# A change to a kernel

A Trainium2 kernel in Tile for eight cores. Each change is traced through the code before it is run; then its result is given, and at the end why.

## The inputs

From the reference program:

~~~python
kernel_name = 'mk_adj_resnorm_d2_adj_r2_2b12ed'
_drawn_inputs = setup_float32
def setup_float32(seed: int=0):
    np.random.seed(seed)
    _w = jnp.asarray
    def _rec_inputs():
        import jax
        import jax.numpy as jnp
        _gk = jax.random.key(0)
        x = -0.000929 + 1 * jax.random.normal(jax.random.fold_in(_gk, 1), (2048, 128), jnp.float32)
        _w = (1.0 + jnp.arange(2048, dtype=jnp.float32)) ** (-0.5)
        _w = _w / _w.mean()
        _pij = jnp.clip(0.000976562 * _w[:, None] * _w[None, :], 0.0, 1.0)
        _a = jax.random.uniform(jax.random.fold_in(_gk, 2), (2048, 2048)) < _pij
        _a = jnp.logical_or(_a, jnp.eye(2048, dtype=bool))
        _af = _a.astype(jnp.float32)
        _af = _af * jax.random.uniform(jax.random.fold_in(_gk, 3), (2048, 2048), jnp.float32, 0.05, 1)
        adj = _af
        return (x, adj)
    x, adj = _rec_inputs()
    def _L0_gnn_setup():
        import jax, jax.numpy as jnp
        import numpy as np
        N = 4096
        D = 128
        key = jax.random.key(0)
        kx, ka, kw1, kw2 = jax.random.split(key, 4)
        x = jax.random.normal(kx, (N, D), dtype=jnp.float32)
        A = jax.random.uniform(ka, (N, N), dtype=jnp.float32)
        s = 0.05
        W1 = jax.random.normal(kw1, (D, D), dtype=jnp.float32) * s
        b1 = jnp.zeros((D,), dtype=jnp.float32)
        W2 = jax.random.normal(kw2, (D, D), dtype=jnp.float32) * s
        b2 = jnp.zeros((D,), dtype=jnp.float32)
        return {'x': x, 'A': A, 'W1': W1, 'b1': b1, 'W2': W2, 'b2': b2}
    _L0_gnn_all = _L0_gnn_setup()
    _L0_gnn_in = {k: v for k, v in _L0_gnn_all.items() if k in ('W1', 'b1', 'W2', 'b2')}
    del _L0_gnn_all
    def _L1_gnn_setup():
        import jax, jax.numpy as jnp
        import numpy as np
        N = 4096
        F_IN = 128
        FILTERS = 128
        EDGE_PROB = 0.004
        key = jax.random.key(0)
        k_x, k_a, k_w1, k_w2, k_w3 = jax.random.split(key, 5)
        x = jax.random.normal(k_x, (N, F_IN), dtype=jnp.float32)
        A = (jax.random.uniform(k_a, (N, N)) < EDGE_PROB).astype(jnp.float32)
        scale = 1.0 / np.sqrt(F_IN)
        W1 = jax.random.normal(k_w1, (F_IN, FILTERS), dtype=jnp.float32) * scale
        W2 = jax.random.normal(k_w2, (F_IN, FILTERS), dtype=jnp.float32) * scale
        W3 = jax.random.normal(k_w3, (F_IN, FILTERS), dtype=jnp.float32) * scale
        return {'x': x, 'A': A, 'W1': W1, 'W2': W2, 'W3': W3}
    _L1_gnn_all = _L1_gnn_setup()
    _L1_gnn_in = {k: v for k, v in _L1_gnn_all.items() if k in ('W1', 'W2', 'W3')}
    del _L1_gnn_all
    return {'x': x, 'adj': adj, 'L0_gnn_W1': _L0_gnn_in['W1'], 'L0_gnn_b1': _L0_gnn_in['b1'], 'L0_gnn_W2': _L0_gnn_in['W2'], 'L0_gnn_b2': _L0_gnn_in['b2'], 'L1_gnn_W1': _L1_gnn_in['W1'], 'L1_gnn_W2': _L1_gnn_in['W2'], 'L1_gnn_W3': _L1_gnn_in['W3']}
def setup_float32(seed=0):
    import zlib
    import numpy as np
    out = dict(_drawn_inputs(seed))
    spreads = {'L0_gnn_b1': (0.0, 0.1), 'L0_gnn_b2': (0.0, 0.1)}
    factors = {}
    for name, (base, spread) in spreads.items():
        noise = np.random.default_rng([zlib.crc32(name.encode()), seed]).standard_normal(out[name].shape)
        drawn = base * np.exp(spread * noise) if base else spread * noise
        out[name] = jnp.asarray(drawn.astype(out[name].dtype))
    for name, factor in factors.items():
        out[name] = (out[name] * factor).astype(out[name].dtype)
    return out
def setup_inputs():
    return {k: jnp.asarray(v).astype(jnp.bfloat16) for k, v in setup_float32(0).items()}
~~~

## The kernel

This version passes the check below.

~~~python
import concourse.bass as bass
from concourse import mybir
from concourse.masks import make_identity
BF = mybir.dt.bfloat16
F32 = mybir.dt.float32
ACT = mybir.ActivationFunctionType
ALU = mybir.AluOpType
ENG = mybir.EngineType
GROUPS = [list(range(8))]
P = 128
F = 128
H = 64
def input_shard_spec():
    return {}
def kernel(tc, ins, outs):
    nc = tc.nc
    x, adj, out = ins["x"], ins["adj"], outs[0]
    a_src = adj[:, :].rearrange("(t p r) j -> t p r j", t=2, r=8)
    x_src = x[:, :].rearrange("(t p r) f -> t p r f", t=2, r=8)
    o_dst = out[:, :].rearrange("(t p r) f -> t p r f", t=2, r=8)
    with (
        tc.sbuf_pool(name="const", bufs=1) as cp,
        tc.sbuf_pool(name="work", bufs=1) as wp,
        tc.psum_pool(name="ptr", bufs=2) as ptr,
        tc.psum_pool(name="pmm", bufs=1) as pmm,
    ):
        every = {}
        mine = {}
        for t in range(2):
            for n in ("h", "o"):
                every[n, t] = wp.tile([P, 8, F], BF, name=f"ev_{n}{t}")
                mine[n, t] = wp.tile([P, F], BF, name=f"mi_{n}{t}")
            for n in ("u", "t", "v"):
                for h in range(2):
                    every[n, t, h] = wp.tile([P, 8, H], BF, name=f"ev_{n}{t}{h}")
                    if n == "u":
                        continue
                    mine[n, t, h] = wp.tile([P, H], BF, name=f"mi_{n}{t}{h}")
        with (
            tc.collective(replica_groups=GROUPS, shared_outs=[e[:] for e in every.values()], sems=len(every)) as cc,
            tc.manual_schedule(engines={ENG.PE, ENG.DVE, ENG.Activation, ENG.SP, ENG.Pool}),
        ):
            sem = dict(zip(every, cc.sems))
            junk = cp.tile([P, 512], BF, name="junk")
            nc.vector.memset(junk[:], 0.0)
            epst = {}
            for e in (1e-5, 9e-5):
                epst[e] = cp.tile([P, 1], F32, name=f"eps{len(epst)}")
                nc.vector.memset(epst[e][:], e)
            jact = cp.tile([P, 1], F32, name="jact")
            bank_no = [0]
            def bank(i, name, cols=F):
                bank_no[0] += 1
                return pmm.tile([P, cols], F32, name=f"{name}_{bank_no[0]}", tag=f"bank{i}")
            def warm(n, cols=128, i=5):
                jps = bank(i, "jps", cols)
                for _ in range(n):
                    nc.tensor.matmul(jps[:], junk[:, :P], junk[:, :cols], start=True, stop=True)
            xs = [cp.tile([P, 8, F], BF, name=f"xs{c}") for c in range(2)]
            anat = {(t, c): cp.tile([P, 1024], BF, name=f"anat{t}{c}") for t in range(2) for c in range(2)}
            w = {n: cp.tile([F, F], BF, name=f"w{n}") for n in (1, 2)}
            bcol = {n: cp.tile([P, 1], BF, name=f"bcol{n}") for n in (1, 2)}
            wl = cp.tile([P, 3, F], BF, name="wl")
            xown = cp.tile([P, 2, F], BF, name="xown")
            nc.scalar.dma_start(out=xs[0][:], in_=x_src[0])
            nc.scalar.activation(jact[:], epst[1e-5][:], ACT.Sqrt)
            pid = nc.sync.partition_id()
            def load_a(t, c, lo=0, hi=P):
                src = a_src[t, lo:hi, bass.ds(pid, 1), c * 1024:(c + 1) * 1024].squeeze(1)
                nc.sync.dma_start(out=anat[t, c][lo:hi, :], in_=src)
            load_a(0, 0)
            load_a(0, 1)
            nc.sync.dma_start(out=xs[1][:], in_=x_src[1])
            load_a(1, 0)
            load_a(1, 1)
            for n in (1, 2):
                nc.sync.dma_start(out=w[n][:], in_=ins[f"L0_gnn_W{n}"][:, :])
                nc.sync.dma_start(out=bcol[n][:], in_=ins[f"L0_gnn_b{n}"][:].unsqueeze(1))
            for i in range(3):
                nc.sync.dma_start(out=wl[:, i, :], in_=ins[f"L1_gnn_W{3 - i}"][:, :])
            x_own = x[:, :].rearrange("(t p r) f -> p t r f", t=2, r=8)[:, :, bass.ds(pid, 1), :].squeeze(2)
            nc.sync.dma_start(out=xown[:], in_=x_own)
            ident = cp.tile([P, P], BF, name="ident")
            make_identity(nc, ident[:])
            wc = cp.tile([P, 4, F], BF, name="wc")
            cmat = wc[:, 0, :]
            nc.vector.tensor_scalar_add(cmat, ident[:], -1.0 / F)
            ident3 = cp.tile([P, P], BF, name="ident3")
            nc.vector.tensor_scalar_mul(ident3[:], ident[:], 3.0)
            warm(7, 512)
            at = {(t, c): cp.tile([P, 8, P], BF, name=f"at{t}{c}") for t in range(2) for c in range(2)}
            turn = [0]
            def transposes(t, c, cuts=((0, 4), (4, 8))):
                for n, (lo, hi) in enumerate(cuts):
                    i = turn[0] % 4
                    turn[0] += 1
                    pool, tag = (ptr, "pt") if i % 2 == 0 else (pmm, f"bank{4 + i // 2}")
                    pt = pool.tile([P, hi - lo, P], BF, name=f"pt{turn[0]}", tag=tag)
                    for r in range(lo, hi):
                        blk = anat[t, c][:].rearrange("p (j r) -> p r j", r=8)[:, r, :]
                        nc.tensor.transpose(pt[:, r - lo, :], blk, ident[:])
                    dst = at[t, c][:, lo:hi, :]
                    if n % 2 == 0:
                        nc.vector.tensor_copy(dst, pt[:])
                    else:
                        nc.scalar.copy(dst, pt[:])
            acc = {}
            def part(v, t, c, lo=0, hi=8):
                for r in range(lo, hi):
                    nc.tensor.matmul(acc[t][:], v[:, r, :], at[t, c][:, r, :], start=c == 0 and r == 0, stop=c == 1 and r == 7)
            def to_sb(eng, src, name):
                d = wp.tile([P, F], BF, name=name)
                (nc.vector.tensor_copy if eng == "v" else nc.scalar.copy)(d[:], src)
                return d
            def send(*key, src=None):
                src = mine[key][:] if src is None else src
                inc = cc.remote_dma_broadcast_einops(every[key][:], src, remote_sem=sem[key], repeat="R p f -> S p R f")
                cc.wait_inc(sem[key], inc, acquire=[every[key][:]])
            def relu_b(eng, src, n, name):
                d = wp.tile([P, P], BF, name=name)
                if eng == "v":
                    nc.vector.tensor_scalar(d[:], src, bf[n][:], 0.0, op0=ALU.add, op1=ALU.max)
                else:
                    nc.scalar.activation(d[:], src, ACT.Relu, bias=bf[n][:])
                return d
            bf = {n: cp.tile([P, 1], F32, name=f"bf{n}") for n in (1, 2)}
            for t in range(2):
                acc[t] = bank(t, "acc")
            transposes(0, 0)
            transposes(0, 1)
            part(xs[0], 0, 0)
            part(xs[1], 0, 1)
            transposes(1, 0)
            ax0 = to_sb("a", acc[0][:], "ax0")
            part(xs[0], 1, 0, 0, 4)
            transposes(1, 1, ((0, 3), (3, 5), (5, 8)))
            part(xs[0], 1, 0, 4, 8)
            nc.gpsimd.tensor_copy(bf[1][:], bcol[1][:])
            nc.gpsimd.tensor_copy(bf[2][:], bcol[2][:])
            def lin1(t, ax):
                hp = bank(2 + t, "hp")
                nc.tensor.matmul(hp[:], w[1][:], ax[:], start=True, stop=True)
                return hp
            def lin2(t, hT):
                gp = bank(2 + t, "gp")
                nc.tensor.matmul(gp[:], hT[:], w[2][:], start=True, stop=True)
                nc.scalar.copy(mine["h", t][:], gp[:])
                send("h", t)
            wsum = cp.tile([P, 3], F32, name="wsum")
            nc.vector.tensor_reduce(wsum[:], wl[:], axis=mybir.AxisListType.X, op=ALU.add)
            nc.gpsimd.tensor_scalar_mul(wsum[:], wsum[:], 1.0 / F)
            wr = cp.tile([P, 3, F], BF, name="wr")
            nc.gpsimd.tensor_tensor(wr[:], wl[:], wsum[:].unsqueeze(2).to_broadcast([P, 3, F]), op=ALU.subtract)
            hp0 = lin1(0, ax0)
            hT0 = relu_b("a", hp0[:], 1, "hT0")
            part(xs[1], 1, 1)
            ax1 = to_sb("v", acc[1][:], "ax1")
            lin2(0, hT0)
            hp1 = lin1(1, ax1)
            hT1 = relu_b("v", hp1[:], 1, "hT1")
            pt = ptr.tile([P, 2, P], BF, name="ptx", tag="pt")
            xT = cp.tile([P, 2, P], BF, name="xT")
            for t in range(2):
                nc.tensor.transpose(pt[:, t, :], xown[:, t, :], ident[:])
            warm(6, i=1)
            lin2(1, hT1)
            nc.scalar.copy(xT[:], pt[:])
            wps = bank(4, "wps", 3 * F)
            nc.tensor.matmul(wps[:], cmat, wr[:], start=True, stop=True)
            warm(10, i=1)
            nc.vector.tensor_copy(wc[:, 1:4, :], wps[:].rearrange("p (j f) -> p j f", j=3))
            for t in range(2):
                acc[t] = bank(t, "acc")
            big = {(t, q): bank(4 + t - 2 * q, "big", 2 * F) for t in range(2) for q in range(2)}
            def project(t, q, lhs, first):
                nc.tensor.matmul(big[t, q][:], lhs, wc[:, 2 * q:2 * q + 2, :], start=first, stop=not first)
            for t in range(2):
                for q in range(2):
                    project(t, q, xT[:, t, :], True)
            part(every["h", 0], 0, 0)
            part(every["h", 0], 1, 0)
            part(every["h", 1], 0, 1)
            rT0 = relu_b("v", acc[0][:], 2, "rT0")
            part(every["h", 1], 1, 1)
            rT1 = relu_b("v", acc[1][:], 2, "rT1")
            project(0, 0, rT0[:], False)
            project(1, 0, rT1[:], False)
            project(0, 1, rT0[:], False)
            project(1, 1, rT1[:], False)
            warm(12, i=1)
            y = {t: wp.tile([P, F], BF, name=f"y{t}") for t in range(2)}
            mu = {t: wp.tile([P, F], BF, name=f"mu{t}") for t in range(2)}
            side = {t: wp.tile([P, 2, F], F32, name=f"side{t}") for t in range(2)}
            sq = wp.tile([P, F], F32, name="sq")
            ss = {}
            def rsqrt(name, src, eps):
                a = wp.tile([P, 1], F32, name=f"ss{name}")
                sd = wp.tile([P, 1], F32, name=f"sd{name}")
                rs = wp.tile([P, 1], F32, name=f"rs{name}")
                nc.scalar.activation(sq[:], src, ACT.Square, accum_out=a[:])
                nc.scalar.activation(sd[:], a[:], ACT.Sqrt, scale=1.0 / F, bias=epst[eps][:])
                nc.vector.reciprocal(rs[:], sd[:])
                return rs
            rs = {}
            for t in range(2):
                rs[t] = rsqrt(f"y{t}", big[t, 0][:, 0:F], 1e-5)
                nc.vector.tensor_scalar_mul(mu[t][:], big[t, 0][:, F:2 * F], rs[t][:])
            for h in range(2):
                for t in range(2):
                    send("u", t, h, src=mu[t][:, h * H:(h + 1) * H])
            for t in range(2):
                nc.scalar.mul(y[t][:], big[t, 0][:, 0:F], rs[t][:])
            for t in range(2):
                nc.vector.tensor_scalar_mul(side[t][:], big[t, 1][:].rearrange("p (j f) -> p j f", j=2), rs[t][:])
            zp = {t: ptr.tile([P, F], F32, name=f"zp{t}", tag="pt") for t in range(2)}
            for t in range(2):
                nc.tensor.matmul(zp[t][:], ident3[:], y[t][:], start=True, stop=False)
            warm(8, i=1)
            def rows(out_ap, src, t, c, h, start, stop):
                for r in range(8):
                    nc.tensor.matmul(out_ap, at[t, c][:, r, :], every[src, c, h][:, r, :], start=start and r == 0, stop=stop and r == 7)
            def step(src, dst, j, order):
                ps = {}
                for h, t, c in order:
                    if c == 0:
                        ps[h, t] = bank(2 * h + t, "st", H)
                    rows(ps[h, t][:], src, t, c, h, c == 0, c == 1)
                    if c == 1:
                        nc.vector.tensor_tensor(mine[dst, t, h][:], ps[h, t][:], side[t][:, j, h * H:(h + 1) * H], op=ALU.add)
                        send(dst, t, h)
            step("u", "t", 0, ((0, 0, 0), (0, 0, 1), (0, 1, 0), (0, 1, 1), (1, 0, 0), (1, 0, 1), (1, 1, 0), (1, 1, 1)))
            step("t", "v", 1, ((0, 0, 0), (0, 1, 0), (0, 0, 1), (0, 1, 1), (1, 0, 0), (1, 0, 1), (1, 1, 0), (1, 1, 1)))
            for h, t, c in ((0, 0, 0), (0, 1, 0), (0, 0, 1), (0, 1, 1), (1, 0, 0), (1, 0, 1), (1, 1, 0), (1, 1, 1)):
                rows(zp[t][:, h * H:(h + 1) * H], "v", t, c, h, False, c == 1 and h == 1)
            rz = rsqrt("z0", zp[0][:], 9e-5)
            nc.vector.tensor_scalar_mul(mine["o", 0][:], zp[0][:], rz[:])
            send("o", 0)
            rz = rsqrt("z1", zp[1][:], 9e-5)
            nc.vector.tensor_scalar_mul(mine["o", 1][:], zp[1][:], rz[:])
            send("o", 1)
            for t in range(2):
                nc.sync.dma_start(out=o_dst[t], in_=every["o", t][:])
~~~

## The check

Each version is built for the chip and then run in the instruction-level simulator with its race detector on. The run must end, and the outputs must be finite and agree with the reference within bounds. A version can fail by a data race, a semaphore race, a deadlock, NaN or inf, wrong values, a read of memory that it has not written, or a refusal by the build. The simulator fills memory that was never written with NaN and refuses most reads of bytes that still belong to an earlier tile. Tile gives a tile its slot at its first write; tiles of one tag take their slots in the order in which the code first writes them, while other ready work may be reordered; a deadlock over slots is found when the kernel is built.

## Change 1, to the kernel above

~~~diff
--- before.py
+++ after.py
@@ -1,5 +1,6 @@
 import concourse.bass as bass
 from concourse import mybir
+from concourse.libnrt import PhysicalAddress, get_dma_mask_from_physical, logical_to_physical_core_id
 from concourse.masks import make_identity
 BF = mybir.dt.bfloat16
 F32 = mybir.dt.float32
@@ -56,6 +57,8 @@
                 jps = bank(i, "jps", cols)
                 for _ in range(n):
                     nc.tensor.matmul(jps[:], junk[:, :P], junk[:, :cols], start=True, stop=True)
+            for t in range(2):
+                nc.vector.memset(every["o", t][:], 0.0)
             xs = [cp.tile([P, 8, F], BF, name=f"xs{c}") for c in range(2)]
             anat = {(t, c): cp.tile([P, 1024], BF, name=f"anat{t}{c}") for t in range(2) for c in range(2)}
             w = {n: cp.tile([F, F], BF, name=f"w{n}") for n in (1, 2)}
@@ -232,11 +235,21 @@
             step("t", "v", 1, ((0, 0, 0), (0, 1, 0), (0, 0, 1), (0, 1, 1), (1, 0, 0), (1, 0, 1), (1, 1, 0), (1, 1, 1)))
             for h, t, c in ((0, 0, 0), (0, 1, 0), (0, 0, 1), (0, 1, 1), (1, 0, 0), (1, 0, 1), (1, 1, 0), (1, 1, 1)):
                 rows(zp[t][:, h * H:(h + 1) * H], "v", t, c, h, False, c == 1 and h == 1)
-            rz = rsqrt("z0", zp[0][:], 9e-5)
-            nc.vector.tensor_scalar_mul(mine["o", 0][:], zp[0][:], rz[:])
-            send("o", 0)
-            rz = rsqrt("z1", zp[1][:], 9e-5)
-            nc.vector.tensor_scalar_mul(mine["o", 1][:], zp[1][:], rz[:])
-            send("o", 1)
+            for t in range(2):
+                rz = rsqrt(f"z{t}", zp[t][:], 9e-5)
+                nc.vector.tensor_scalar_mul(mine["o", t][:], zp[t][:], rz[:])
+            for arm in tc.SwitchCoreId([ENG.Pool]):
+                first = arm.logical - arm.logical % 8
+                phys = [logical_to_physical_core_id(first + r, arm.node_id_4, trn_type="TRN2") for r in range(8)]
+                masks = [get_dma_mask_from_physical(p, phys[0]) for p in phys]
+                rank = arm.logical % 8
+                dst = PhysicalAddress.from_phys(phys[0], node_id=arm.node_id_4)
+                for t in range(2):
+                    cc.remote_dma(
+                        every["o", t][:, rank, :], mine["o", t][:], remote_sem=sem["o", t],
+                        pid=dst.pnc, routing_id=dst.rid, dma_engine_mask=masks[rank],
+                    )
+                    if rank == 0:
+                        cc.wait_inc(sem["o", t], sum(m.bit_count() for m in masks), acquire=[every["o", t][:]])
             for t in range(2):
                 nc.sync.dma_start(out=o_dst[t], in_=every["o", t][:])
~~~

### Trace

1. The diff, in order.
- Import: `PhysicalAddress`, `get_dma_mask_from_physical`, `logical_to_physical_core_id`.
- After `warm` is defined: a DVE `memset` to 0.0 of `every["o", t]`, two tiles of `[P, 8, F]` BF.
- Tail, normalisation: two separate blocks become one loop over t using `rsqrt(f"z{t}", ...)`, `zp[t]`, `mine["o", t]`.
- Tail, transport: the two `send("o", t)` calls, each with a broadcast and a `cc.wait_inc`, are removed. In their place stands `tc.SwitchCoreId([ENG.Pool])`, with `cc.remote_dma` to one destination and a `cc.wait_inc` under `if rank == 0`.
- The last two `nc.sync.dma_start(out=o_dst[t], in_=every["o", t][:])` lines are unchanged and stay outside the switch.

2. Does the memset fit and is it legal? VectorE writes SBUF, BF, 8 × 128 × 2 = 2048 bytes per partition for each t. The tiles already existed, so no space is added. Each memset covers all eight r slots, so no byte of either tile is unwritten afterwards. This closes.

3. Can the early memset collide with a late remote write into the same tile on rank 0? Rank 0 executes both memsets on DVE before `nc.vector.tensor_tensor(mine[dst, t, h][:], ...)` for the t and v stages. The Trainium skill's PSUM page gives VectorE a strict FIFO queue. A peer k issues its "o" write after its `zp` products, which read `every["v", c, h]`. That tile includes rank 0's share, sent after rank 0's DVE produced it, and `send` waits on `sem[key]` with an acquire of the tile. The chain is memset, rank 0's later DVE result, rank 0's send, peer's wait, peer's matmul, peer's norm, peer's remote write. The memset is ordered before it, for r = 0, 4 and 7 alike.

4. Is the normalisation loop sound? Trip t = 0 reads `zp[0]`, writes `sq`, `ssz0`, `sdz0`, `rsz0`, then `mine["o", 0]`. Trip t = 1 uses `z1` names and reuses `sq`, which is a write after a write on ScalarE only. Names match the old ones. The `zp` banks get no new writer: the last matmul on each is h = 1, c = 1, r = 7. The Square then reads PSUM on ACT and the multiply reads it on DVE, in dependency through `rs`. The values of `mine["o", t]` are unchanged.

5. Remote transfers, by rank. With `first = 0`, `phys` has eight entries and `dst` is built from `phys[0]` in every arm.
- Rank 0: writes `every["o", 0][:, 0, :]` on core 0, waits, then does t = 1 and waits.
- Rank 4: writes slice 4 of core 0's tile for t = 0 and t = 1, no wait.
- Rank 7: writes slice 7, no wait.
Source and destination are both `[P, F]` BF. The eight slices are disjoint, and their order agrees with `o_dst`, whose r index is the rank. Core 0 thus receives all 8 × 128 rows per t.

6. Do the counts agree? The wait expects the sum over `masks` of `bit_count()`. Each sender r passes `masks[r]` and signals `sem["o", t]` once for that t, so the eight contributions are the summands if each engine of the mask posts +1. The Trainium skill's DMA page states the participating-engine +1 scheme for ordinary DMAs; the exact increment of `remote_dma` is in code not printed. Separate semaphores for t = 0 and t = 1 mean neither can fill the other's count. On cores 1 to 7 `sem["o", t]` receives nothing and is not waited on.

7. Can the rank 0 wait block for ever? Rank 0 sends its own t = 0 share before waiting, and peers send both shares without waiting on rank 0's "o". Nothing a peer needs for these sends comes after that wait. No cycle.

8. Is the SP read on core 0 ordered after the arrivals? The `acquire=[every["o", t][:]]` sits in the Pool switch, and the `dma_start` reading that tile comes after it in the code. How an acquire inside an arm is carried to SP is builder behaviour outside the printed lines; the dependency through the tile is declared. No race follows from the lines.

9. What does SP read on cores 1 to 7? The only printed writer of `every["o", t]` on such a core is the memset: every `remote_dma` has `pid=dst.pnc` and `routing_id=dst.rid` of `phys[0]`. A core's own arm, say rank 4, does not write its own `every["o", t]` either, since its slice goes to core 0. So at the end core 4 holds 0.0 in all eight slices of both t.

10. What reaches DRAM? `nc.sync.dma_start(out=o_dst[t], in_=every["o", t][:])` runs unconditionally. Core 0 writes 2 × 128 × 8 = 2048 correct rows. Cores 1 to 7 each write 2048 rows of zeros into their own `outs[0]`. Before the change, the removed broadcast `repeat="R p f -> S p R f"` filled all eight ranks' tiles, so every core held the reference. The kernel prints no output sharding, only `input_shard_spec` returning `{}`, so `outs[0]` is the full result on each core.

11. Weighing. The memory is finite and written; the memset against the remote write is closed by step 3's chain, and the counts by step 6. What remains is step 10: on every schedule seven cores' outputs are zeros. If the comparison reads only the first core's copy, the kernel should pass; that choice is not printed. Lesser risks are the acquire inside a Pool arm and the increment of `remote_dma`. With outputs required to agree on the cores that write them, the forecast is finite but wrong values, held with moderate confidence.

Verdict before the run: it gives wrong values (chance of passing: 45 in 100).

### Result

The version passed the check.

## Why change 1 passed

A near version failed with a data race:

~~~text
concourse.bass_interp.WorkerRaceCondition: Worker process crashed during simulation: 1 (exit code 1)
Worker 1 raised bass_rust.RaceCondition: Multi-core race on ev_o0_108: prior op issued by core 0, current op issued by core 0 (detected on core 0)
WRITE(ev_o0_108) without proper synchronization with prior op WRITE(ev_o0_108) which is core 0 Pool instruction #12, but this WRITE is only synchronized with core 0 Pool instructions through #11.
Prior Instruction I-283 :  PL Memset wait:S[DMAHOSTGEN0_88]>=16 out=[dt.bfloat16@ev_o0_108_set:[[1024, 128], [1, 1024]]] mode=Const constant=0  update:S[Pool_88]++1 layer=timed_kernel
[cut]
~~~

From that version to this one:

~~~diff
--- before.py
+++ after.py
@@ -58,4 +58,6 @@
                 for _ in range(n):
                     nc.tensor.matmul(jps[:], junk[:, :P], junk[:, :cols], start=True, stop=True)
+            for t in range(2):
+                nc.vector.memset(every["o", t][:], 0.0)
             xs = [cp.tile([P, 8, F], BF, name=f"xs{c}") for c in range(2)]
             anat = {(t, c): cp.tile([P, 1024], BF, name=f"anat{t}{c}") for t in range(2) for c in range(2)}
@@ -153,6 +155,4 @@
             wr = cp.tile([P, 3, F], BF, name="wr")
             nc.gpsimd.tensor_tensor(wr[:], wl[:], wsum[:].unsqueeze(2).to_broadcast([P, 3, F]), op=ALU.subtract)
-            for t in range(2):
-                nc.gpsimd.memset(every["o", t][:], 0.0)
             hp0 = lin1(0, ax0)
             hT0 = relu_b("a", hp0[:], 1, "hT0")
~~~

The easiest place to break is core 0's own push into the tile it has just zeroed. In the arm with `rank == 0`, `cc.remote_dma` writes `every["o", t][:, rank, :]` on the same core where `nc.vector.memset(every["o", t][:], 0.0)` wrote all eight slices.

The push reads `mine["o", t][:]`, which `nc.vector.tensor_scalar_mul(mine["o", t][:], zp[t][:], rz[:])` produces on the Vector engine. The memset stands earlier on that in-order queue, so waiting for the multiply covers it. A peer's push is held by step 3's chain through core 0's sends.

The near version put the memset on Pool after `wr`. Its message says the write to `ev_o0` is synchronized with Pool only through #11, while the memset is #12. Instruction #11 is likely the `nc.gpsimd.tensor_tensor` of `wr`, whose result reaches the push through the `wps` matmul. Nothing that the push waits for read the Pool memset's result. The deciding rule comes from the message: issue from Pool does not order the DMA's write after an earlier Pool instruction.

On core 0 the SP read waits through `acquire=`. Cores 1 to 7 store finite zeros, and the pass shows that the check accepts this; likely it compares core 0's copy.

On a chip. No chip run of this version is shown, and a pass in the simulator leaves that open.

The trace in hindsight. Step 10 went wrong: "so `outs[0]` is the full result on each core". `input_shard_spec` concerns inputs; that every core's copy is compared was assumed. The printed check says only that the outputs must agree. The code hinted otherwise: the added memset gives cores 1 to 7 something finite to store, which makes sense only if their copies need not hold the result. Step 11 named that possibility and weighed it too low.

Step 3 followed only "peer's remote write". It never asked what orders core 0's own push after the memset, the pair that raced in the near version. The `mine["o", t]` operand gives the answer.

Step 3 lets `send` wait, and steps 5 and 7 let rank 0 wait between its sends. By default `cc.wait_inc` itself executes nothing; later accesses to the acquired buffers wait. Step 8 left open what is settled: after the join, the SP read waits for the largest total over the arms. So step 6 is false where it says that on cores 1 to 7 the semaphore "receives nothing and is not waited on": their SP read waits for core 0's total too, and the join pads their count up to it, so they do not hang.

To carry over. When a remote push replaces a broadcast and its destination is first zeroed locally, check on the receiving core, for its own push too, that the push waits for the memset itself, or for a compute instruction, not merely a send, that comes after the memset on the memset's engine, or for an explicit drain there. Settle whose output is compared before calling zeros on other cores wrong.
